# A change to a kernel

A Trainium2 kernel in Tile for eight cores. Each change is traced through the code before it is run; then its result is given, and at the end why.

## The inputs

From the reference program:

~~~python
kernel_name = 'mk_audio_tower_d1_tok_audfeat512_r4_81dd2d'
~~~

The reference program's inputs, by name, type and shape, before any split over the cores:

~~~text
x: bfloat16 [32, 125, 24]
L0_tok_W: bfloat16 [128, 120]
L0_tok_b: bfloat16 [128]
L0_tok_gamma: bfloat16 [128]
L0_tok_beta: bfloat16 [128]
L0_attn_Wq: bfloat16 [128, 128]
L0_attn_bq: bfloat16 [128]
L0_attn_Wk: bfloat16 [128, 128]
L0_attn_bk: bfloat16 [128]
L0_attn_Wv: bfloat16 [128, 128]
L0_attn_bv: bfloat16 [128]
L0_attn_Wo: bfloat16 [128, 128]
L0_attn_bo: bfloat16 [128]
L0_ffn_gate_w: bfloat16 [16, 128]
L0_ffn_re_w1: bfloat16 [16, 128, 512]
L0_ffn_re_b1: bfloat16 [16, 512]
L0_ffn_re_w2: bfloat16 [16, 512, 128]
L0_ffn_re_b2: bfloat16 [16, 128]
L0_ffn_se_w1: bfloat16 [2, 128, 512]
L0_ffn_se_b1: bfloat16 [2, 512]
L0_ffn_se_w2: bfloat16 [2, 512, 128]
L0_ffn_se_b2: bfloat16 [2, 128]
~~~

## The kernel

This version passes the check below.

~~~python
import contextlib
import ml_dtypes
import numpy as np
import concourse.bass as bass
import concourse.tile as tile
from concourse import mybir
BF = mybir.dt.bfloat16
F32 = mybir.dt.float32
ACTF = mybir.ActivationFunctionType
OP = mybir.AluOpType
AX = mybir.AxisListType
T, NB, NT, H, F, E, SH = 121, 4, 484, 128, 512, 16, 2
PN = 2 * T
NE = E + SH
ALL8 = [list(range(8))]
def input_shard_spec():
    return {"x": (("core_a", "core_b", "hbm"), None, None)}
def _consts():
    p = np.arange(128)
    ident = np.eye(128, dtype=np.float32)
    cols = np.zeros((128, 8), np.float32)
    cols[:, 0] = (p // 16) % 2 == 0
    cols[:, 1] = (p // 16) % 2 == 1
    cols[:, 2] = -(p % 32 == 16).astype(np.float32)
    cols[:, 3] = -(p % 32 == 0).astype(np.float32)
    cols[:, 4] = p == 127
    cols[:, 5] = -0.5 * (p != 127)
    a = np.concatenate([ident, cols], 1).astype(ml_dtypes.bfloat16)
    blk = (p[:, None] // 16 == p[None, :] // 16).astype(np.float32)
    cen = ident - 1.0 / 128
    cen0 = cen.copy()
    cen0[:, 127] = 0.0
    mean = np.full((128, 128), 1.0 / 128, np.float32)
    b = np.concatenate([blk, cen, cen0, mean], 1).astype(ml_dtypes.bfloat16)
    return a, b
def kernel(tc, ins, outs):
    nc = tc.nc
    V, S, G, PE = nc.vector, nc.scalar, nc.gpsimd, nc.tensor
    out = outs[0]
    ca_np, cb_np = _consts()
    ca_d = nc.inline_tensor(ca_np, name="ca_tab")
    cb_d = nc.inline_tensor(cb_np, name="cb_tab")
    ET = mybir.EngineType
    with contextlib.ExitStack() as st:
        st.enter_context(tc.manual_schedule(engines={ET.PE, ET.Activation, ET.DVE, ET.SP}))
        cp = st.enter_context(tc.sbuf_pool(name="const", bufs=1))
        wp = st.enter_context(tc.sbuf_pool(name="weights", bufs=1))
        fr = cp.tile([T, NB, 120], BF, name="fr")
        nc.sync.dma_start(out=fr[:], in_=bass.AP(ins["x"][:, :, :].tensor, 0, [[24, T], [3000, NB], [1, 120]]))
        ca = cp.tile([128, 136], BF, name="ca")
        nc.scalar.dma_start(out=ca[:], in_=ca_d[:, :])
        idb = ca[:, 0:128]
        wc = cp.tile([128, 120], BF, name="wc")
        nc.sync.dma_start(out=wc[:], in_=ins["L0_tok_W"][:, :])
        vecs = cp.tile([128, 8], BF, name="vecs")
        def ldvec(eng, i, k):
            eng.dma_start(out=vecs[:, i : i + 1], in_=ins[k][:].rearrange("(p o) -> p o", o=1))
        ldvec(nc.scalar, 0, "L0_tok_b")
        S.preload_act_table_set("natural_log_exp_and_others")
        for i, k in enumerate(("L0_tok_gamma", "L0_tok_beta", "L0_attn_bq", "L0_attn_bk", "L0_attn_bv", "L0_attn_bo")):
            ldvec(G, i + 1, k)
        cb = cp.tile([128, 512], BF, name="cb")
        nc.sync.dma_start(out=cb[:], in_=cb_d[:, :])
        blk, cen, cen0, onem = (cb[:, 128 * i : 128 * i + 128] for i in range(4))
        wa = cp.tile([128, 4, 128], BF, name="wa")
        for i, k in enumerate("qkvo"):
            nc.sync.dma_start(out=wa[:, i, :], in_=ins["L0_attn_W" + k][:, :])
        gw = cp.tile([16, 128], BF, name="gw")
        nc.sync.dma_start(out=gw[:], in_=ins["L0_ffn_gate_w"][:, :])
        w1 = wp.tile([128, NE, F], BF, name="w1")
        w1b = wp.tile([127, NE, F], BF, name="w1b")
        w1p = wp.tile([128, NE, F], BF, name="w1p")
        w2 = wp.tile([128, NE, 4, H], BF, name="w2")
        groups = [("se", 0, 2, 0), ("re", 0, 4, 2), ("re", 4, 8, 6), ("re", 8, 12, 10), ("re", 12, 16, 14)]
        b2 = cp.tile([128, 128], BF, name="b2")
        V.memset(b2[:], 0.0)
        def load_group(pre, lo, hi, s):
            n = hi - lo
            s1 = ins[f"L0_ffn_{pre}_w1"][lo:hi]
            nc.sync.dma_start(out=w1[:, s : s + n, :], in_=s1.rearrange("e p f -> p e f"))
            nc.sync.dma_start(
                out=w1b[:, s : s + n, :],
                in_=bass.AP(s1.tensor, lo * H * F + 127 * F, [[0, 127], [H * F, n], [1, F]]),
            )
            nc.sync.dma_start(out=w1p[127:128, s : s + n, :], in_=ins[f"L0_ffn_{pre}_b1"][lo:hi, :].rearrange("(o e) f -> o e f", o=1))
            nc.sync.dma_start(
                out=w2[:, s : s + n, :, :],
                in_=ins[f"L0_ffn_{pre}_w2"][lo:hi].rearrange("e (p c) h -> p e c h", c=4),
            )
        eps = cp.tile([128, 2], F32, name="eps")
        V.memset(eps[:, 0:1], 1e-5)
        V.memset(eps[:, 1:2], 1e-6)
        nhalf = cp.tile([128, 1], F32, name="nhalf")
        V.memset(nhalf[:], -0.5)
        eps5, eps6 = eps[:, 0:1], eps[:, 1:2]
        zz = cp.tile([128, 128], BF, name="zz")
        V.memset(zz[:], 0.0)
        PT = cp.tile([128, NB, 8, 128], BF, name="PT")
        V.memset(PT[:, :, :, T:128], 0.0)
        NM = cp.tile([T, NB, 256], BF, name="NM")
        V.memset(NM[:], 0.0)
        vaug = cp.tile([T, NB, 8, 17], BF, name="vaug")
        V.memset(vaug[:], 1.0)
        W18 = cp.tile([T, 4, 128], BF, name="W18")
        V.memset(W18[:], 0.0)
        V.memset(W18[:, :, 16:18], 0.5)
        gbuf = [cp.tile([128, 4, 256], BF, name=f"gb{i}") for i in range(3)]
        for g in gbuf:
            V.memset(g[:, :, PN:256], 0.0)
        rsb = cp.tile([T, 2, 128], F32, name="rsb")
        V.memset(rsb[:], 1.0)
        wTs = cp.tile([128, 4, 128], BF, name="wTs")
        V.memset(wTs[:], 0.0)
        res = [cp.tile([128, n, H], BF, name=f"res{i}") for i, n in enumerate((2, 1, 1))]
        for r_ in res:
            V.memset(r_[:], 0.0)
        p2 = st.enter_context(tc.psum_pool(name="psL2", bufs=2))
        pa = st.enter_context(tc.psum_pool(name="psA", bufs=1))
        pz = st.enter_context(tc.psum_pool(name="psZ", bufs=1))
        ps = contextlib.ExitStack()
        pb = ps.enter_context(tc.psum_pool(name="psB", bufs=2))
        pc = ps.enter_context(tc.psum_pool(name="psC", bufs=2))
        def mm(o, l, r, start=True, stop=True):
            PE.matmul(o, l, r, start=start, stop=stop)
        acc0 = pz.tile([128, 4, 128], F32, tag="z", name="acc0")
        def warm(n, w=512):
            for _ in range(n):
                mm(acc0[:].rearrange("p j h -> p (j h)")[:, 0:w], idb, cb[:, 0:w])
        hv = [slice(PN * i, PN * i + PN) for i in range(2)]
        h = cp.tile([128, NT], F32, name="h")
        st6 = cp.tile([128, 2, 6], F32, name="st6")
        fT = cp.tile([120, NB, T], BF, name="fT")
        wcT = cp.tile([120, 128], BF, name="wcT")
        vf = cp.tile([128, 8], F32, name="vf")
        cf = cp.tile([128, 8], F32, name="cf")
        idf = cp.tile([128, 128], F32, name="idf")
        me, mo, ce, co, e127, lsc = (cf[:, i : i + 1] for i in range(6))
        cg_, cbe_, bq_, bk_, _, bo_ = (vf[:, i : i + 1] for i in range(1, 7))
        fps = [pb.tile([128, 2, 128], BF, tag="s", name="fps") for q in range(2)]
        wps = pc.tile([128, 128], BF, tag="n", name="wps")
        for b in range(2):
            PE.transpose(fps[0][0:120, b, 0:T], fr[:, b, :], idb[0:T, 0:T])
        PE.transpose(wps[0:120, :], wc[:], idb)
        for b in range(2):
            PE.transpose(fps[1][0:120, b, 0:T], fr[:, 2 + b, :], idb[0:T, 0:T])
        V.tensor_copy(fT[:, 0:2, :], fps[0][0:120, :, 0:T])
        V.tensor_copy(wcT[:], wps[0:120, :])
        V.tensor_copy(fT[:, 2:4, :], fps[1][0:120, :, 0:T])
        V.tensor_copy(vf[:, 0:1], vecs[:, 0:1])
        V.tensor_copy(cf[:], ca[:, 128:136])
        V.tensor_copy(idf[:], idb)
        for q in range(2):
            hps = p2.tile([128, PN], F32, tag="l2", name="hps")
            mm(hps[:], wcT[:], fT[:, 2 * q : 2 * q + 2, :].rearrange("p b t -> p (b t)"))
            S.activation(h[:, hv[q]], hps[:], ACTF.Relu, bias=vf[:, 0:1])
            V.bn_stats(st6[:, q, :], h[:, hv[q]])
        V.tensor_copy(w1[0:1, 0, 0:1], st6[0:1, 1, 0:1])
        stall = cp.tile([128, 8, 12], F32, name="stall")
        with tc.collective(replica_groups=ALL8, shared_outs=[stall[:]], sems=1) as cc:
            (recv,) = cc.sems
            inc = cc.remote_dma_broadcast_einops(stall[:], st6[:].rearrange("p q s -> p (q s)"), remote_sem=recv, repeat="R p f -> S p R f")
            cc.wait_inc(recv, inc, acquire=[stall[:]])
        for g in groups:
            load_group(*g)
        nc.sync.dma_start(out=b2[0:16, :], in_=ins["L0_ffn_re_b2"][:, :])
        nc.sync.dma_start(out=b2[16:18, :], in_=ins["L0_ffn_se_b2"][:, :])
        wT = cp.tile([128, 4, 128], BF, name="wT")
        wTps = pc.tile([128, 4, 128], BF, tag="n", name="wTps")
        for i in range(4):
            PE.transpose(wTps[:, i, :], wa[:, i, :], idb)
        S.activation(wT[:], wTps[:], ACTF.Copy)
        warm(5)
        gwf = cp.tile([16, 128], F32, name="gwf")
        gm = cp.tile([16, 2], F32, name="gm")
        V.tensor_copy(vf[:, 1:7], vecs[:, 1:7])
        V.tensor_reduce(gm[:, 0:1], gw[:], AX.X, OP.add)
        V.tensor_scalar(gm[:, 1:2], gm[:, 0:1], 1.0 / 128, None, OP.mult)
        V.tensor_scalar(gwf[:], gw[:], gm[:, 1:2], None, OP.subtract)
        gps = pb.tile([128, 16], F32, tag="s", name="gps")
        PE.transpose(gps[:], gwf[:], idf[0:16, 0:16])
        bops = pb.tile([128, 2], F32, tag="s", name="bops")
        mm(bops[:, 0:1], wT[:, 3, :], vecs[:, 5:6])
        mm(bops[:, 1:2], cen, vecs[:, 2:3])
        warm(3)
        gwh = cp.tile([128, 16], BF, name="gwh")
        gwl = cp.tile([128, 16], BF, name="gwl")
        bop = cp.tile([128, 2], F32, name="bop")
        ceng = cp.tile([128, 128], BF, name="ceng")
        V.tensor_scalar(ceng[:], cen, cg_, None, OP.mult)
        mv = cp.tile([128, 2], F32, name="mv")
        V.bn_aggr(mv[:], stall[:].rearrange("p r s -> p (r s)"))
        AB = cp.tile([128, 8], F32, name="AB")
        S.activation(AB[:, 2:3], mv[:, 1:2], ACTF.Ln, bias=eps5)
        S.activation(AB[:, 3:4], AB[:, 2:3], ACTF.Exp, scale=-0.5)
        V.tensor_copy(bop[:, 1:2], bops[:, 1:2])
        yb = cp.tile([128, NT], BF, name="yb")
        aT = cp.tile([128, NT], BF, name="aT")
        for p in range(2):
            V.tensor_scalar(yb[:, hv[p]], h[:, hv[p]], mv[:, 0:1], AB[:, 3:4], OP.subtract, OP.mult)
        def norm(srcs, nm, row127, lhs, bias):
            ycs, sqs, y0s, vps, lvs, rss = [], [], [], [], [], []
            for i, src in enumerate(srcs):
                yc = pb.tile([128, PN], F32, tag="s", name="yc")
                mm(yc[:], lhs, src)
                ycs.append(yc)
            for i, src in enumerate(srcs):
                sq = cp.tile([128, PN], BF, name=f"sq{nm}{i}")
                S.activation(sq[:], ycs[i][:], ACTF.Square, **bias)
                sqs.append(sq)
                if row127:
                    y0 = pb.tile([128, PN], F32, tag="s", name="y0")
                    mm(y0[:], cen0, src)
                    y0s.append(y0)
                else:
                    y0s.append(ycs[i])
            warm(1, 256)
            for i in range(len(srcs)):
                vp = pc.tile([128, PN], F32, tag="n", name="vp")
                mm(vp[:], onem, sqs[i][:])
                lv = cp.tile([128, PN], F32, name=f"lv{nm}{i}")
                rs = cp.tile([128, PN], F32, name=f"rs{nm}{i}")
                S.activation(lv[:], vp[:], ACTF.Ln, bias=eps5)
                S.activation(rs[:], lv[:], ACTF.Exp, scale=lsc if row127 else -0.5)
                rss.append(rs)
            return y0s, rss
        y0s, rss = norm([yb[:, hv[p]] for p in range(2)], "a", False, ceng[:], dict(bias=bop[:, 1:2]))
        warm(4)
        V.tensor_copy(gwh[:], gps[:])
        V.tensor_tensor(gwl[:], gps[:], gwh[:], OP.subtract)
        V.tensor_tensor(bop[:, 0:1], bops[:, 0:1], bo_, OP.add)
        V.tensor_tensor(AB[:, 0:1], AB[:, 3:4], cg_, OP.mult)
        V.scalar_tensor_tensor(AB[:, 1:2], mv[:, 0:1], AB[:, 0:1], cbe_, OP.mult, OP.subtract)
        V.tensor_tensor(AB[:, 4:5], bop[:, 0:1], AB[:, 1:2], OP.subtract)
        for p in range(2):
            V.scalar_tensor_tensor(aT[:, hv[p]], y0s[p][:], bop[:, 1:2], rss[p][:], OP.add, OP.mult)
        yres = cp.tile([128, NT], F32, name="yres")
        kT = cp.tile([128, NT], BF, name="kT")
        qT = cp.tile([128, NT], BF, name="qT")
        ks = cp.tile([128, NT], F32, name="ks")
        kr = cp.tile([128, NT], BF, name="kr")
        qh = cp.tile([128, NT], BF, name="qh")
        km = [cp.tile([128, NT], BF, name=f"km{i}") for i in range(2)]
        qm = [cp.tile([128, NT], BF, name=f"qm{i}") for i in range(2)]
        qa = [cp.tile([128, NT], BF, name=f"qa{i}") for i in range(2)]
        otok = cp.tile([T, NB, 128], BF, name="otok")
        orec = cp.tile([T, NB, 8], F32, name="orec")
        oT = cp.tile([128, NT], BF, name="oT")
        h2 = cp.tile([128, NT], F32, name="h2")
        h2b = cp.tile([128, NT], BF, name="h2b")
        h2l = cp.tile([128, NT], BF, name="h2l")
        xT = cp.tile([128, NT], BF, name="xT")
        lgs = cp.tile([16, NT], F32, name="lgs")
        qps, ksps, vps = [], [], []
        for p in range(2):
            kps = p2.tile([128, PN], F32, tag="l2", name="kps")
            mm(kps[:], wT[:, 1, :], aT[:, hv[p]])
            V.tensor_scalar(kT[:, hv[p]], kps[:], bk_, 0.0, OP.add, OP.max)
            qps.append(pb.tile([128, PN], F32, tag="s", name="qps"))
            mm(qps[p][:], wT[:, 0, :], aT[:, hv[p]])
        for p in range(2):
            ksps = pc.tile([128, PN], F32, tag="n", name="ksps")
            mm(ksps[:], blk, kT[:, hv[p]])
            S.activation(qT[:, hv[p]], qps[p][:], ACTF.Relu, bias=bq_)
            S.activation(ks[:, hv[p]], ksps[:], ACTF.Ln, bias=eps6)
            S.activation(kr[:, hv[p]], ks[:, hv[p]], ACTF.Exp, scale=-1.0)
        for p in range(2):
            vps.append(p2.tile([128, 2, 128], F32, tag="l2", name="vps"))
            for b in range(2):
                mm(vps[p][0:T, b, :], aT[:, (2 * p + b) * T : (2 * p + b + 1) * T], wT[:, 2, :])
        warm(2)
        for p in range(2):
            S.activation(vaug[:, 2 * p : 2 * p + 2, :, 0:16], vps[p][0:T, :, :].rearrange("p b (h d) -> p b h d", d=16), ACTF.Copy)
        for i, (m, cc_) in enumerate(((me, ce), (mo, co))):
            V.tensor_scalar(km[i][:], kT[:], m, cc_, OP.mult, OP.add)
        for p in range(2):
            V.tensor_tensor(qh[:, hv[p]], qT[:, hv[p]], kr[:, hv[p]], OP.mult)
            for i, m in enumerate((me, mo)):
                V.tensor_scalar(qm[i][:, hv[p]], qh[:, hv[p]], m, None, OP.mult)
        S.activation(yres[:], h[:], ACTF.Identity, bias=AB[:, 4:5], scale=AB[:, 0:1])
        def scores(p, g):
            sp = (pc if g % 2 else pb).tile([128, 2, 2, 128], F32, tag="n" if g % 2 else "s", name="sp")
            r = slice(32 * g, 32 * g + 32)
            for par in range(2):
                for b in range(2):
                    c = slice((2 * p + b) * T, (2 * p + b + 1) * T)
                    PE.matmul(sp[0:T, b, par, 0:T], qm[par][r, c], kT[r, c], start=True, stop=True, tile_position=(32 * g, 0))
            V.tensor_reduce(NM[:, 2 * p : 2 * p + 2, 32 * g + 16 : 32 * g + 129 : 112], sp[0:T, :, :, 0:T], AX.X, OP.max)
        nmp = [None, None]
        def tmax(p):
            nmp[p] = nmps = pa.tile([128, 2, 2, 128], BF, tag="m", name="nmps")
            for par in range(2):
                for b in range(2):
                    PE.transpose(nmps[:, par, b, 0:T], NM[:, 2 * p + b, par * 128 : par * 128 + 128], idb[0:T, 0:T])
        def addmax(p):
            nmps = nmp[p]
            for par in range(2):
                V.tensor_tensor(
                    qa[par][:, hv[p]].rearrange("p (b t) -> p b t", b=2),
                    nmps[:, par, :, 0:T],
                    qm[par][:, hv[p]].rearrange("p (b t) -> p b t", b=2),
                    OP.add,
                )
        def probs(p, g):
            sp = p2.tile([128, 2, 2, 128], F32, tag="l2", name="sp2")
            r = slice(32 * g, 32 * g + 32)
            for par in range(2):
                for b in range(2):
                    c = slice((2 * p + b) * T, (2 * p + b + 1) * T)
                    PE.matmul(sp[0:T, b, par, 0:T], km[par][r, c], qa[par][r, c], start=True, stop=True, tile_position=(32 * g, 0))
            S.activation(PT[0:T, 2 * p : 2 * p + 2, 2 * g : 2 * g + 2, 0:T], sp[0:T, :, :, 0:T], ACTF.Exp)
        ops = [None, None]
        def pv(p, g):
            if g == 0:
                ops[p] = (pa if p else pc).tile([128, 2, 8, 17], F32, tag="m" if p else "n", name="ops")
            for hh in (2 * g, 2 * g + 1):
                for b in range(2):
                    mm(ops[p][:, b, hh, :], PT[0:T, 2 * p + b, hh, :], vaug[:, 2 * p + b, hh, :])
        def ao1(p):
            bs = slice(2 * p, 2 * p + 2)
            V.reciprocal(orec[:, bs, :], ops[p][0:T, :, :, 16])
            V.tensor_tensor(
                otok[:, bs, :].rearrange("p b (h d) -> p b h d", d=16),
                ops[p][0:T, :, :, 0:16],
                orec[:, bs, :].unsqueeze(3).to_broadcast([T, 2, 8, 16]),
                OP.mult,
            )
        def ao2(p):
            otps = pa.tile([128, 2, 128], BF, tag="m", name="otps")
            for b in range(2):
                PE.transpose(otps[:, b, 0:T], otok[:, 2 * p + b, :], idb[0:T, 0:T])
            V.tensor_copy(oT[:, hv[p]].rearrange("c (b t) -> c b t", b=2), otps[:, :, 0:T])
        wop = [None, None]
        def ao3(p):
            c = hv[p]
            wops = wop[p] = (pa if p else pc).tile([128, PN], F32, tag="m" if p else "n", name="wops")
            mm(wops[:], wT[:, 3, :], oT[:, c])
            V.tensor_tensor(h2b[:, c], wops[:], yres[:, c], OP.add)
        def h2f(p):
            V.tensor_tensor(h2[:, hv[p]], wop[p][:], yres[:, hv[p]], OP.add)
            V.tensor_tensor(h2l[:, hv[p]], h2[:, hv[p]], h2b[:, hv[p]], OP.subtract)
        def jv(t, p):
            return t[:, hv[p]].rearrange("c (q j) -> c j q", j=2)
        ln = [None, None]
        def ln2b(p):
            y0, rs = ln[p]
            V.scalar_tensor_tensor(
                xT[:, hv[p]].rearrange("c (j q) -> c q j", j=2),
                y0[:].rearrange("c (q j) -> c q j", j=2),
                e127,
                rs[:].rearrange("c (q j) -> c q j", j=2),
                OP.add,
                OP.mult,
            )
        lgps = [None, None]
        def logits(p):
            lgps[p] = (pa if p else p2).tile([16, PN], F32, tag="m" if p else "l2", name="lgp")
            mm(lgps[p][:], gwh[:], h2b[:, hv[p]], True, False)
            mm(lgps[p][:], gwh[:], h2l[:, hv[p]], False, False)
            mm(lgps[p][:], gwl[:], h2b[:, hv[p]], False, True)
        def logits2(p):
            V.tensor_tensor(lgs[:, hv[p]], lgps[p][:], ln[p][1][0:16, :], OP.mult)
        def zero():
            mm(acc0[:].rearrange("p j h -> p (j h)"), zz[:], cb[:], True, False)
        def racc(p):
            for j in range(2):
                for t in (h2b, h2l):
                    mm(acc0[0:T, 2 * p + j, :], jv(t, p)[:, j, :], idb, False, False)
        for g in range(4):
            scores(0, g)
        scores(1, 0)
        tmax(0)
        addmax(0)
        for g in range(1, 4):
            scores(1, g)
            probs(0, g - 1)
        probs(0, 3)
        tmax(1)
        addmax(1)
        pv(0, 0)
        pv(0, 1)
        probs(1, 0)
        pv(0, 2)
        pv(0, 3)
        ao1(0)
        probs(1, 1)
        ao2(0)
        probs(1, 2)
        ao3(0)
        yc = pb.tile([128, PN], F32, tag="s", name="yc")
        mm(yc[:], cen, h2b[:, hv[0]])
        sq = cp.tile([128, PN], BF, name="sqb0")
        S.activation(sq[:], yc[:], ACTF.Square)
        probs(1, 3)
        h2f(0)
        y0 = pb.tile([128, PN], F32, tag="s", name="y0")
        mm(y0[:], cen0, h2b[:, hv[0]])
        vp = pc.tile([128, PN], F32, tag="n", name="vp")
        mm(vp[:], onem, sq[:])
        lv = cp.tile([128, PN], F32, name="lvb0")
        rs0 = cp.tile([128, PN], F32, name="rsb0")
        S.activation(lv[:], vp[:], ACTF.Ln, bias=eps5)
        S.activation(rs0[:], lv[:], ACTF.Exp, scale=lsc)
        ln[0] = [y0, rs0]
        S.preload_act_table_set("gelu_and_others")
        for g in range(4):
            pv(1, g)
        zero()
        racc(0)
        logits(0)
        ln2b(0)
        logits2(0)
        V.tensor_scalar(w2[:, 0:2, :, :], w2[:, 0:2, :, :], 0.5, None, OP.mult)
        for s in range(NE):
            G.tensor_tensor(w1p[0:127, s, :], w1[0:127, s, :], w1b[:, s, :], OP.subtract)
        ps.close()
        p1 = st.enter_context(tc.psum_pool(name="psL1", bufs=2))
        wg = cp.tile([T, 4, 16], F32, name="wg")
        gt = [{n: cp.tile([T, 2, 16], F32, name=f"{n}{p}") for n in ("lg", "z", "msk", "th", "den", "ex")} for p in range(2)]
        for p in range(2):
            gt[p]["t8"] = cp.tile([T, 2, 8], F32, name=f"t8{p}")
            gt[p]["sm"] = cp.tile([T, 2], F32, name=f"sm{p}")
        def bc(ap):
            return ap.to_broadcast([T, 2, 16])
        def gate0(p):
            lps = (pa if p else p2).tile([128, 2, 16], F32, tag="m" if p else "l2", name="lps")
            for j in range(2):
                PE.transpose(lps[0:T, j, :], jv(lgs, p)[:, j, :], idf[0:16, 0:16])
            d = gt[p]
            V.tensor_copy(d["lg"][:], lps[0:T, :, :])
            for j in range(2):
                V.max(d["t8"][:, j, :], d["lg"][:, j, :])
            V.tensor_tensor(d["z"][:], d["lg"][:], bc(d["t8"][:, :, 0:1]), OP.subtract)
            V.tensor_tensor(d["msk"][:], d["lg"][:], bc(d["t8"][:, :, 3:4]), OP.is_ge)
        def gate_exp(p):
            S.activation(gt[p]["th"][:], gt[p]["z"][:], ACTF.Tanh, scale=0.5)
        def gate_exp2(p):
            d = gt[p]
            V.tensor_scalar(d["den"][:], d["th"][:], -1.0, 1.0, OP.mult, OP.add)
            V.reciprocal(d["den"][:], d["den"][:])
            V.scalar_tensor_tensor(d["ex"][:], d["th"][:], 1.0, d["den"][:], OP.add, OP.mult)
        def gate1(p):
            gate_exp2(p)
            d = gt[p]
            V.tensor_reduce(d["sm"][:], d["ex"][:], AX.X, OP.add)
            V.reciprocal(d["sm"][:], d["sm"][:])
            V.scalar_tensor_tensor(d["z"][:], d["ex"][:], -1.0, bc(d["sm"][:].unsqueeze(2)), OP.add, OP.mult)
        def gate2(p):
            gate_exp2(p)
            d = gt[p]
            V.tensor_tensor(d["ex"][:], d["ex"][:], d["msk"][:], OP.mult)
            V.tensor_reduce(d["sm"][:], d["ex"][:], AX.X, OP.add)
            V.reciprocal(d["sm"][:], d["sm"][:])
            V.tensor_tensor(wg[:, 2 * p : 2 * p + 2, :], d["ex"][:], bc(d["sm"][:].unsqueeze(2)), OP.mult)
            V.tensor_copy(W18[:, 2 * p : 2 * p + 2, 0:16], wg[:, 2 * p : 2 * p + 2, :])
        def gate3(p):
            w18ps = pa.tile([128, 2, 128], BF, tag="m", name="w18ps")
            for j in range(2):
                PE.transpose(w18ps[:, j, 0:T], W18[:, 2 * p + j, :], idb[0:T, 0:T])
            V.tensor_copy(wTs[:, 2 * p : 2 * p + 2, 0:T], w18ps[:, :, 0:T])
        acc = [cp.tile([T, 2, 128], F32, name=f"acc{p}") for p in range(2)]
        allr = [cp.tile([128, 8, n * H], BF, name=f"allr{i}") for i, n in enumerate((2, 1, 1))]
        ov = out[:, :, :].rearrange("a t h -> (a t h)").rearrange("(r q p f) -> q p r f", r=8, q=2, p=T)
        LAST = 3
        units = [(s, 0, (0, 1)) for s in range(NE)] + [(s, 1, (0, 1)) for s in range(NE - LAST)]
        units += [(s, 1, (j,)) for j in range(2) for s in range(NE - LAST, NE)]
        def l1(u):
            s, p, js = units[u]
            n = T * len(js)
            c0 = PN * p + T * js[0]
            w1v = w1p[:, s, :].rearrange("k (p c) -> k c p", c=4)
            lp = p1.tile([128, 4, 256], F32, tag="l1", name="lp")
            for c in range(4):
                mm(lp[:, c, 0:n], w1v[:, c, :], xT[:, c0 : c0 + n])
            S.activation(gbuf[u % 3][:, :, 0:n], lp[:, :, 0:n], ACTF.Gelu)
        def l2(u, o, first, last):
            s, p, js = units[u]
            gb = gbuf[u % 3]
            for i in range(len(js)):
                for c in range(4):
                    mm(o[:, i, :], gb[:, c, i * T : i * T + 128], w2[:, s, c, :], first and c == 0, last and c == 3 and (first or i == 1))
        def finish(i):
            with tc.collective(replica_groups=ALL8, shared_outs=[allr[i][:]], sems=1) as cc:
                (recv,) = cc.sems
                inc = cc.remote_dma_broadcast_einops(
                    allr[i][:], res[i][:].rearrange("p j h -> p (j h)"), remote_sem=recv, repeat="R p f -> S p R f"
                )
                cc.wait_inc(recv, inc, acquire=[allr[i][:]])
            if i == 0:
                nc.sync.dma_start(out=ov[0], in_=allr[0][0:T, :, :])
            else:
                o = ov[1][:, :, (i - 1) * H : i * H]
                nc.sync.dma_start(out=o[:, 0:4, :], in_=allr[i][0:T, 0:4, :])
                (nc.sync if i == 1 else nc.scalar).dma_start(out=o[:, 4:8, :], in_=allr[i][0:T, 4:8, :])
        def b2add():
            ob = pa.tile([128, 2, 128], F32, tag="m", name="ob")
            for j in range(2):
                mm(ob[:, j, :], wTs[:, j, :], b2[:], True, True)
            V.tensor_tensor(acc[0][:], ob[0:T, :, :], acc[0][:], OP.add)
        vs = cp.tile([T, 4], F32, name="vs")
        pair1 = {}
        def p1_sq():
            yc = pa.tile([128, PN], F32, tag="m", name="yc1")
            mm(yc[:], cen, h2b[:, hv[1]])
            pair1["sq"] = sq = cp.tile([128, PN], BF, name="sqb1")
            S.activation(sq[:], yc[:], ACTF.Square)
        def p1_var():
            vp = pa.tile([T, 2], F32, tag="m", name="vp1")
            sqv = pair1["sq"][:].rearrange("c (q j) -> c j q", j=2)
            for j in range(2):
                mm(vp[:, j : j + 1], sqv[:, j, :], onem[:, 0:1])
            V.tensor_scalar(vs[:, 0:2], vp[:], 1e-5, None, OP.add)
            G.tensor_tensor(vs[:, 2:4], vs[:, 0:2], nhalf[0:T, :].to_broadcast([T, 2]), OP.pow)
        def p1_bc():
            V.tensor_copy(rsb[:, :, 0:127], vs[:, 2:4].unsqueeze(2).to_broadcast([T, 2, 127]))
        def p1_rs():
            rp = pa.tile([128, 2, 128], F32, tag="m", name="rp")
            for j in range(2):
                mm(rp[:, j, 0:T], rsb[:, j, :], idf[0:T, 0:T])
            rs1 = cp.tile([128, PN], F32, name="rs1")
            V.tensor_copy(rs1[:].rearrange("c (q j) -> c j q", j=2), rp[:, :, 0:T])
            pair1["rs"] = rs1
        def p1_x():
            y0 = pa.tile([128, PN], F32, tag="m", name="y01")
            mm(y0[:], cen0, h2b[:, hv[1]])
            ln[1] = [y0, pair1["rs"]]
            ln2b(1)
        def p1_lg():
            logits(1)
            logits2(1)
        def p1_b2():
            for j in range(2):
                mm(acc0[:, 2 + j, :], wTs[:, 2 + j, :], b2[:], False, False)
        steps = {
            1: lambda: ao1(1),
            2: lambda: ao2(1),
            3: lambda: (ao3(1), h2f(1)),
            4: lambda: p1_sq(),
            5: lambda: gate3(0),
            6: lambda: p1_var(),
            7: lambda: b2add(),
            8: lambda: (zero(), racc(1)),
            9: lambda: p1_bc(),
            10: lambda: p1_rs(),
            11: lambda: p1_x(),
            12: lambda: p1_lg(),
            13: lambda: gate0(1),
            14: lambda: (gate_exp(1), gate1(1)),
            15: lambda: (gate_exp(1), gate2(1)),
            16: lambda: gate3(1),
            17: lambda: p1_b2(),
        }
        l1(0)
        gate0(0)
        gate_exp(0)
        gate1(0)
        for u, (s, p, js) in enumerate(units):
            if u + 1 < len(units):
                l1(u + 1)
            if u == 1:
                gate_exp(0)
            if s < 2:
                l2(u, acc0[:, 2 * p : 2 * p + 2, :], False, s == 1)
                if u == 1:
                    gate2(0)
                if s == 1:
                    V.tensor_copy(acc[p][:], acc0[0:T, 2 * p : 2 * p + 2, :])
            else:
                o = p2.tile([128, 2, 128], F32, tag="l2", name="o")
                l2(u, o, True, True)
                e = s - 2
                for i, j in enumerate(js):
                    if s < NE - 1:
                        dst = acc[p][:, j, :]
                    else:
                        dst = res[0][0:T, j, :] if p == 0 else res[1 + j][0:T, 0, :]
                    V.scalar_tensor_tensor(dst, o[0:T, i, :], wg[:, 2 * p + j, e : e + 1], acc[p][:, j, :], OP.mult, OP.add)
                if s == NE - 1:
                    finish(0 if p == 0 else 1 + js[0])
            if u in steps:
                steps[u]()
~~~

## The check

Each version is built for the chip and then run in the instruction-level simulator with its race detector on. The run must end, and the outputs must be finite and agree with the reference within bounds. A version can fail by a data race, a semaphore race, a deadlock, NaN or inf, wrong values, a read of memory that it has not written, or a refusal by the build. The simulator fills memory that was never written with NaN and refuses most reads of bytes that still belong to an earlier tile. Tile gives a tile its slot at its first write; tiles of one tag take their slots in the order in which the code first writes them, while other ready work may be reordered; a deadlock over slots is found when the kernel is built. The race detector takes semaphore waits and drains, with what follows from them, as order. Queue order serves between TensorE's matmuls and transposes, except in the row-tile case below; on another engine it does not order a compute instruction's write after an earlier compute instruction's read, whatever the distance. It also counts as data races, when nothing orders them, two engines on one PSUM bank and 32-partition quadrant, reads included; two matmuls from different row tiles of one tiling mode into one bank and quadrant; and two Pool instructions in which different Q7 cores both read or both write the same 16 partitions, the cores being counted from each operand's start partition. A wait on an engine's compute instruction covers its earlier compute instructions. Most reads of SBUF or PSUM bytes last written under another tensor's name are refused, padding included.

## Change 1, to the kernel above

~~~diff
--- before.py
+++ after.py
@@ -25,7 +25,7 @@
     cols[:, 3] = -(p % 32 == 0).astype(np.float32)
     cols[:, 4] = p == 127
     cols[:, 5] = -0.5 * (p != 127)
-    a = np.concatenate([ident, cols], 1).astype(ml_dtypes.bfloat16)
+    a = np.concatenate([ident, cols, 2 * ident], 1).astype(ml_dtypes.bfloat16)
     blk = (p[:, None] // 16 == p[None, :] // 16).astype(np.float32)
     cen = ident - 1.0 / 128
     cen0 = cen.copy()
@@ -47,9 +47,9 @@
         wp = st.enter_context(tc.sbuf_pool(name="weights", bufs=1))
         fr = cp.tile([T, NB, 120], BF, name="fr")
         nc.sync.dma_start(out=fr[:], in_=bass.AP(ins["x"][:, :, :].tensor, 0, [[24, T], [3000, NB], [1, 120]]))
-        ca = cp.tile([128, 136], BF, name="ca")
+        ca = cp.tile([128, 264], BF, name="ca")
         nc.scalar.dma_start(out=ca[:], in_=ca_d[:, :])
-        idb = ca[:, 0:128]
+        idb, idb2 = ca[:, 0:128], ca[:, 136:264]
         wc = cp.tile([128, 120], BF, name="wc")
         nc.sync.dma_start(out=wc[:], in_=ins["L0_tok_W"][:, :])
         vecs = cp.tile([128, 8], BF, name="vecs")
@@ -359,12 +359,12 @@
             mm(lgps[p][:], gwl[:], h2b[:, hv[p]], False, True)
         def logits2(p):
             V.tensor_tensor(lgs[:, hv[p]], lgps[p][:], ln[p][1][0:16, :], OP.mult)
-        def zero():
-            mm(acc0[:].rearrange("p j h -> p (j h)"), zz[:], cb[:], True, False)
+        def zero(p):
+            mm(acc0[:, 2 * p : 2 * p + 2, :], zz[:], cb[:, 0:256], True, False)
         def racc(p):
             for j in range(2):
                 for t in (h2b, h2l):
-                    mm(acc0[0:T, 2 * p + j, :], jv(t, p)[:, j, :], idb, False, False)
+                    mm(acc0[0:T, 2 * p + j, :], jv(t, p)[:, j, :], idb2, False, False)
         for g in range(4):
             scores(0, g)
         scores(1, 0)
@@ -404,12 +404,11 @@
         S.preload_act_table_set("gelu_and_others")
         for g in range(4):
             pv(1, g)
-        zero()
+        zero(0)
         racc(0)
         logits(0)
         ln2b(0)
         logits2(0)
-        V.tensor_scalar(w2[:, 0:2, :, :], w2[:, 0:2, :, :], 0.5, None, OP.mult)
         for s in range(NE):
             G.tensor_tensor(w1p[0:127, s, :], w1[0:127, s, :], w1b[:, s, :], OP.subtract)
         ps.close()
@@ -421,37 +420,37 @@
             gt[p]["sm"] = cp.tile([T, 2], F32, name=f"sm{p}")
         def bc(ap):
             return ap.to_broadcast([T, 2, 16])
-        def gate0(p):
-            lps = (pa if p else p2).tile([128, 2, 16], F32, tag="m" if p else "l2", name="lps")
-            for j in range(2):
-                PE.transpose(lps[0:T, j, :], jv(lgs, p)[:, j, :], idf[0:16, 0:16])
+        def gate(p):
             d = gt[p]
-            V.tensor_copy(d["lg"][:], lps[0:T, :, :])
-            for j in range(2):
-                V.max(d["t8"][:, j, :], d["lg"][:, j, :])
-            V.tensor_tensor(d["z"][:], d["lg"][:], bc(d["t8"][:, :, 0:1]), OP.subtract)
-            V.tensor_tensor(d["msk"][:], d["lg"][:], bc(d["t8"][:, :, 3:4]), OP.is_ge)
-        def gate_exp(p):
-            S.activation(gt[p]["th"][:], gt[p]["z"][:], ACTF.Tanh, scale=0.5)
-        def gate_exp2(p):
-            d = gt[p]
-            V.tensor_scalar(d["den"][:], d["th"][:], -1.0, 1.0, OP.mult, OP.add)
-            V.reciprocal(d["den"][:], d["den"][:])
-            V.scalar_tensor_tensor(d["ex"][:], d["th"][:], 1.0, d["den"][:], OP.add, OP.mult)
-        def gate1(p):
-            gate_exp2(p)
-            d = gt[p]
-            V.tensor_reduce(d["sm"][:], d["ex"][:], AX.X, OP.add)
-            V.reciprocal(d["sm"][:], d["sm"][:])
-            V.scalar_tensor_tensor(d["z"][:], d["ex"][:], -1.0, bc(d["sm"][:].unsqueeze(2)), OP.add, OP.mult)
-        def gate2(p):
-            gate_exp2(p)
-            d = gt[p]
-            V.tensor_tensor(d["ex"][:], d["ex"][:], d["msk"][:], OP.mult)
-            V.tensor_reduce(d["sm"][:], d["ex"][:], AX.X, OP.add)
-            V.reciprocal(d["sm"][:], d["sm"][:])
-            V.tensor_tensor(wg[:, 2 * p : 2 * p + 2, :], d["ex"][:], bc(d["sm"][:].unsqueeze(2)), OP.mult)
-            V.tensor_copy(W18[:, 2 * p : 2 * p + 2, 0:16], wg[:, 2 * p : 2 * p + 2, :])
+            lg, z, msk, th, den, ex, t8, sm = (d[n][:] for n in ("lg", "z", "msk", "th", "den", "ex", "t8", "sm"))
+            def logits_t():
+                lps = (pa if p else p2).tile([128, 2, 16], F32, tag="m" if p else "l2", name="lps")
+                for j in range(2):
+                    PE.transpose(lps[0:T, j, :], jv(lgs, p)[:, j, :], idf[0:16, 0:16])
+                V.tensor_copy(lg, lps[0:T, :, :])
+            def mx(j):
+                V.max(t8[:, j, :], lg[:, j, :])
+            return dict(
+                lt=logits_t,
+                m0=lambda: mx(0),
+                m1=lambda: mx(1),
+                z1=lambda: V.tensor_tensor(z, lg, bc(t8[:, :, 0:1]), OP.subtract),
+                msk=lambda: V.tensor_tensor(msk, lg, bc(t8[:, :, 3:4]), OP.is_ge),
+                th=lambda: S.activation(th, z, ACTF.Tanh, scale=0.5),
+                den=lambda: V.tensor_scalar(den, th, -1.0, 1.0, OP.mult, OP.add),
+                rec=lambda: V.reciprocal(den, den),
+                ex=lambda: V.scalar_tensor_tensor(ex, th, 1.0, den, OP.add, OP.mult),
+                exm=lambda: V.tensor_tensor(ex, ex, msk, OP.mult),
+                sm=lambda: V.tensor_reduce(sm, ex, AX.X, OP.add),
+                smr=lambda: V.reciprocal(sm, sm),
+                z2=lambda: V.scalar_tensor_tensor(z, ex, -1.0, bc(sm.unsqueeze(2)), OP.add, OP.mult),
+                wg=lambda: V.tensor_tensor(wg[:, 2 * p : 2 * p + 2, :], ex, bc(sm.unsqueeze(2)), OP.mult),
+                w18=lambda: V.tensor_copy(W18[:, 2 * p : 2 * p + 2, 0:16], wg[:, 2 * p : 2 * p + 2, :]),
+            )
+        g0, g1 = gate(0), gate(1)
+        def run(g, names):
+            for n in names.split():
+                g[n]()
         def gate3(p):
             w18ps = pa.tile([128, 2, 128], BF, tag="m", name="w18ps")
             for j in range(2):
@@ -491,11 +490,11 @@
                 o = ov[1][:, :, (i - 1) * H : i * H]
                 nc.sync.dma_start(out=o[:, 0:4, :], in_=allr[i][0:T, 0:4, :])
                 (nc.sync if i == 1 else nc.scalar).dma_start(out=o[:, 4:8, :], in_=allr[i][0:T, 4:8, :])
-        def b2add():
+        def b2add(p):
             ob = pa.tile([128, 2, 128], F32, tag="m", name="ob")
             for j in range(2):
-                mm(ob[:, j, :], wTs[:, j, :], b2[:], True, True)
-            V.tensor_tensor(acc[0][:], ob[0:T, :, :], acc[0][:], OP.add)
+                mm(ob[:, j, :], wTs[:, 2 * p + j, :], b2[:], True, True)
+            V.tensor_tensor(acc[p][:], ob[0:T, :, :], acc[p][:], OP.add)
         vs = cp.tile([T, 4], F32, name="vs")
         pair1 = {}
         def p1_sq():
@@ -527,46 +526,56 @@
         def p1_lg():
             logits(1)
             logits2(1)
-        def p1_b2():
-            for j in range(2):
-                mm(acc0[:, 2 + j, :], wTs[:, 2 + j, :], b2[:], False, False)
+        N = lambda: None
         steps = {
-            1: lambda: ao1(1),
-            2: lambda: ao2(1),
-            3: lambda: (ao3(1), h2f(1)),
-            4: lambda: p1_sq(),
-            5: lambda: gate3(0),
-            6: lambda: p1_var(),
-            7: lambda: b2add(),
-            8: lambda: (zero(), racc(1)),
-            9: lambda: p1_bc(),
-            10: lambda: p1_rs(),
-            11: lambda: p1_x(),
-            12: lambda: p1_lg(),
-            13: lambda: gate0(1),
-            14: lambda: (gate_exp(1), gate1(1)),
-            15: lambda: (gate_exp(1), gate2(1)),
-            16: lambda: gate3(1),
-            17: lambda: p1_b2(),
+            0: (N, N, lambda: run(g0, "ex sm smr z2")),
+            1: (N, N, lambda: ao2(1)),
+            2: (lambda: run(g0, "den rec ex exm sm smr wg"), N, N),
+            3: (N, N, lambda: ao3(1)),
+            4: (N, lambda: g0["w18"](), lambda: h2f(1)),
+            5: (N, N, p1_sq),
+            6: (N, N, lambda: gate3(0)),
+            7: (N, N, p1_var),
+            8: (N, N, lambda: b2add(0)),
+            9: (N, N, p1_bc),
+            10: (N, N, p1_rs),
+            11: (N, N, p1_x),
+            12: (N, N, p1_lg),
+            13: (N, N, lambda: (zero(1), racc(1))),
+            14: (N, N, lambda: run(g1, "lt")),
+            15: (lambda: run(g1, "m0"), lambda: run(g1, "m1"), lambda: run(g1, "z1 msk")),
+            16: (lambda: run(g1, "den"), lambda: run(g1, "rec"), lambda: run(g1, "ex")),
+            17: (lambda: run(g1, "sm"), lambda: run(g1, "smr"), lambda: run(g1, "z2")),
+            18: (N, N, N),
+            19: (lambda: run(g1, "den rec ex exm sm smr wg"), N, N),
+            21: (N, N, lambda: run(g1, "w18")),
+            22: (N, N, lambda: gate3(1)),
+            24: (N, N, lambda: b2add(1)),
         }
+        tanh_after = {2: g0, 17: g1, 19: g1}
+        def l1x(u):
+            if u < len(units):
+                l1(u)
+                if u in tanh_after:
+                    tanh_after[u]["th"]()
         l1(0)
-        gate0(0)
-        gate_exp(0)
-        gate1(0)
+        run(g0, "lt m0 m1 z1 msk")
+        g0["th"]()
+        l1(1)
+        ao1(1)
+        run(g0, "den rec")
         for u, (s, p, js) in enumerate(units):
-            if u + 1 < len(units):
-                l1(u + 1)
-            if u == 1:
-                gate_exp(0)
+            l1x(u + 2)
+            pre, mid, post = steps.get(u, (N, N, N))
             if s < 2:
                 l2(u, acc0[:, 2 * p : 2 * p + 2, :], False, s == 1)
-                if u == 1:
-                    gate2(0)
+                pre()
                 if s == 1:
-                    V.tensor_copy(acc[p][:], acc0[0:T, 2 * p : 2 * p + 2, :])
+                    V.tensor_scalar(acc[p][:], acc0[0:T, 2 * p : 2 * p + 2, :], 0.5, None, OP.mult)
             else:
                 o = p2.tile([128, 2, 128], F32, tag="l2", name="o")
                 l2(u, o, True, True)
+                pre()
                 e = s - 2
                 for i, j in enumerate(js):
                     if s < NE - 1:
@@ -574,7 +583,8 @@
                     else:
                         dst = res[0][0:T, j, :] if p == 0 else res[1 + j][0:T, 0, :]
                     V.scalar_tensor_tensor(dst, o[0:T, i, :], wg[:, 2 * p + j, e : e + 1], acc[p][:, j, :], OP.mult, OP.add)
+                    if i == 0:
+                        mid()
                 if s == NE - 1:
                     finish(0 if p == 0 else 1 + js[0])
-            if u in steps:
-                steps[u]()
+            post()
~~~

### Trace

1. Hunks, in order.
- `_consts`: `a` gains `2 * ident`, so the table has 128+8+128 = 264 columns.
- `ca` grows to [128, 264] BF; `idb2 = ca[:, 136:264]`.
- `zero(p)` writes only columns `2p:2p+2` of `acc0`; `racc` multiplies by `idb2`.
- `zero(0)` replaces `zero()`; the DVE halving of `w2[:, 0:2]` goes.
- `gate0`, `gate_exp`, `gate1`, `gate2` become a dict of small steps from `gate(p)`, over the tiles lg, z, msk, th, den, ex, t8, sm.
- `b2add(p)` serves both pairs; `p1_b2` goes.
- `steps` becomes (pre, mid, post) triples on new unit numbers; `tanh_after = {2: g0, 17: g1, 19: g1}`; `l1x`.
- The loop runs `l1` two units ahead over `gbuf[u % 3]`; `acc0` is evacuated with a factor 0.5; `ao1(1)` moves before the loop.

2. Constants. The DMA `ca[:]` from `ca_d[:, :]` has 264 columns on both sides. The slice `ca[:, 128:136]` still holds the eight `cols`, because the new block is appended after them. The value 2.0 is exact in bf16. `ca` grows by 256 bytes per partition, which is small. Closed.

3. Does the scale of the shared experts survive? `acc0` for pair 0 now holds 2·h2 (from `idb2`) plus the unhalved sum of the two shared experts. `tensor_scalar(acc[p][:], acc0[...], 0.5, ...)` gives h2 + 0.5·sum. The bias goes through `W18[:, :, 16:18]` = 0.5 in `wTs`, and `b2add(p)` adds it after the evacuation (u=8 after u=1; u=24 after u=19), so it is not halved again. The values agree.

4. Does the narrower `zero(p)` lose partial sums? The Trainium skill's PSUM page says that a matmul with `first_mm` clears the written bits over the whole 2 KiB bank, on the quadrants written, while the data stay. `zero(0)` is issued before `racc(0)`, and pair 0's sums then go on with start=False through u=0 and u=1. `zero(1)` comes after u=13, when `acc[0]` was already copied out at u=1, so clearing pair 0's bits harms nothing. `racc(1)` follows `zero(1)` in `steps[13]`, then `l2` at u=18 (s=0) and u=19 (s=1) accumulates. The result is read at u=19. The other half's bits are not relied on.

5. Does `l1` two ahead overwrite a `gbuf` still in use? At u=0, `l1x(2)` writes gbuf[2]. At u=1, `l1x(3)` writes gbuf[0], whose last reader is `l2(0)`, issued in the previous trip. At u=17, `l1x(19)` writes gbuf[1], last read by `l2(16)` (16 % 3 = 1), already issued. Each write therefore follows its old reader in code order, and the tracked tile access makes the cross-engine wait. `lp` has two slots of 4 KiB; its third use at u=0 waits for the GELU of unit 0, which depends only on earlier work.

6. `ao1(1)` before the loop reads `ops[1]`, written by `pv(1, g)` for g = 0..3 before `ps.close()`. Next in tag "m" comes `otps` at u=1, then `wops` at u=3, last read by `h2f(1)` at u=4, and `yc1` only at u=5. The tag order matches the last readers.

7. Gate of pair 0. Is each operand written before it is read? Before the loop: "lt m0 m1 z1 msk", then `th`, then `l1(1)`, `ao1(1)`, "den rec". In trip u=0, the first line is `l1x(u + 2)`, that is `l1x(2)`. Inside, `if u in tanh_after` uses the argument, 2, which is a key. So the second `th` of `g0` is traced at the start of trip 0. The second z, `z2`, is in the post slot of `steps[0]`: "ex sm smr z2". The second Tanh therefore reads `z` as `z1` left it, and `z2` is written afterwards.

8. Consequence for pair 0. At u=2 pre, "den rec ex exm sm smr wg" uses `th` = tanh(z1/2). The old code ran `gate_exp(0)` at u=1, after `gate1(0)` had written the new `z`, so the weights came from exponentials of first-softmax differences. Now they come from exponentials of the logit differences directly. The values are finite but different. Nothing later recomputes `th` for `g0`, since 2 is its only key.

9. Gate of pair 1. Key 17 is met by `l1x(17)`, which is called at trip u = 15, at its start. There `g1["th"]()` runs `S.activation(th, z, ACTF.Tanh, scale=0.5)` with `z` of pair 1. Who has written `gt[1]["z"]` by then? The candidates are `z1` and `z2` of `g1`. `z1` is in the post slot of `steps[15]`: `run(g1, "z1 msk")`, which is traced after `l1x(17)` in that same trip. `z2` is in `steps[17]` post. The earlier trip 14 runs only "lt", which writes `lg`. No memset touches this tile: it is made by `cp.tile([T, 2, 16], F32, name=f"{n}{p}")`, under its own name z1.

10. So the first access to that tile, in code order, is a read. Can reordering rescue it? Dependencies are drawn from the traced order, so the write in `z1` is a write after that read, and must come later. Activation is also manually scheduled. On any order kept by the code the Tanh reads bytes nobody has written; the tile does not even have a slot at that point, as a slot comes with the first write.

11. The remaining key, 19, fires in trip u=17 at its start, while `z2` is in that trip's post slot: the same offset by one trip. All three keys are early by one. "den" at u=16 pre would use the `th` from trip 15, so the unwritten bytes would flow on into `den`, `ex` and `wg`.

12. Other places. `w18` of `g0` at u=4 mid comes after `wg` at u=2 and before `gate3(0)` at u=6. `wg` of `g1` at u=19 pre precedes its first use at u=20. `gate3(1)` at 22 follows "w18" at 21 and precedes `b2add(1)` at 24. These hold.

13. Weighing. Two faults are certain: the pair 0 weights are wrong in value, seen only when outputs are compared, and the pair 1 Tanh reads a never-written `z` tile, which stops the build or the run before any comparison. The second is met first. The forecast is a failure by a read of memory that was never written, with a refusal or a slot deadlock in the build as the less likely label for the same read.

Verdict before the run: it reads memory that it has not written, or goes out of bounds (chance of passing: 2 in 100).

### Result

The version read memory that it had not written, or went out of bounds.

~~~text
concourse.bass_interp.WorkerFailure: Worker process crashed during simulation: 1 (exit code 1), 2 (exit code 1), 3 (exit code 1), 4 (exit code 1), 5 (exit code 1), 6 (exit code 1), 7 (exit code 1), 8 (exit code 1)
Worker 1 raised RuntimeError: Attempt to read data for sbuf tensor z1_581 (id: 89) accessed memory that's uninitialized
(The other workers' errors are in this exception's `raised`, and on stderr.)
~~~

## Trying a fix

Steps 9 to 11 found this fault. The message's `z1_581` is pair 1's `z` tile, named by `f"{n}{p}"`, and Worker 1 reports the Tanh at key 17 reading it. Raising keys 2, 17 and 19 by one mends all three early calls, including the one of step 8.

~~~diff
--- before.py
+++ after.py
@@ -553,5 +553,5 @@
             24: (N, N, lambda: b2add(1)),
         }
-        tanh_after = {2: g0, 17: g1, 19: g1}
+        tanh_after = {3: g0, 18: g1, 20: g1}
         def l1x(u):
             if u < len(units):
~~~

Keys 3, 18 and 20 fire in trips 1, 16 and 18: after `z2` of trip 0, `z1` of trip 15 and `z2` of trip 17, and before `den` of trips 2, 16 and 19. Each `ex` also reads the intended `th`. The Activation queue now waits for Vector work that depends only on earlier units, so no cycle appears. PSUM stays at eight banks. A hidden value or slot fault in the moved steps is the remaining risk, and looks small. Chance of passing: 90 in 100.

The patched version passed the check.

Worker 1's message names only the tensor; that the reader is the Tanh of key 17 follows from the code. The run confirms that the three raised keys remove the unwritten read and that the outputs agree. It did not test each key alone, and the patched version was not run on a chip. The patch cures the fault: each Tanh now follows its writer of `z`. It gives up one trip of lead, so pair 1's `den` in trip 16 stands in the same trip as its Tanh. The rest of the change is kept.

## Why change 1 failed

The rule that decides the case is the check's: most reads of memory that was never written are refused, and this Tanh's read of `z` is one of them. Which access comes first follows from the order of the code. In the kernel before the change, `gate0(1)` at step 13 wrote `z` before `gate_exp(1)` at 14.

A chip would be harmed, though not by those bytes. Trip 17's Tanh for pair 1, like trip 0's for pair 0, reads `z` as `z1` left it, so the last weights of both pairs never use the first softmax that `z2` holds. That follows from the code; it was not run.

The trace in hindsight. The forecast was right. Step 9 decided it. One claim is false. Step 11 says "the unwritten bytes would flow on into `den`, `ex` and `wg`". They reach `den`, `ex`, `sm` and then `z2`, but not `wg`: the Tanh of key 19, in trip 17, overwrites `th` from `z` holding `z1`, and u=19 recomputes `den`, `ex` and `sm` before `wg`. The result settles the doubt in step 13: the build finished and the simulator refused the read. No run showed pair 0's wrong weights (step 8) by themselves, since the failing run ended before outputs were compared. The patched version lacks them: `z2` of trip 0 now comes before pair 0's second Tanh in trip 1.

To carry over. When a software-pipelined loop issues work for a later unit and a side table is keyed by that later unit, convert each key to its real trip and check that the operand's writer comes in an earlier trip or slot.
